# A change to a kernel

A Trainium2 kernel in Tile for eight cores. Each change is traced through the code before it is run; then its result is given, and at the end why.

## The reference

~~~python
import numpy as np
import jax
import jax.numpy as jnp
def _softmax(x, axis=-1):
    return jax.nn.softmax(x, axis=axis)
def _gelu(x):
    return jax.nn.gelu(x, approximate=True)
def _silu(x):
    return jax.nn.silu(x)
def _sigmoid(x):
    return jax.nn.sigmoid(x)
def _layernorm(x, axis=-1, eps=1e-05):
    m = jnp.mean(x, axis=axis, keepdims=True)
    v = jnp.var(x, axis=axis, keepdims=True)
    return (x - m) / jnp.sqrt(v + eps)
def _scatter_add(tgt, idx, src, axis=0):
    return tgt.at[idx].add(src)
def _segment_sum(src, seg, n):
    return jax.ops.segment_sum(src, seg, n)
kernel_name = 'mk_adj_preln_d2_adj_r2_2b9f6e'
def setup_float32(seed: int=0):
    np.random.seed(seed)
    _w = jnp.asarray
    def _rec_inputs():
        import jax
        import jax.numpy as jnp
        _gk = jax.random.key(0)
        x = -0.0005963 + 1.001 * jax.random.normal(jax.random.fold_in(_gk, 1), (3327, 256), jnp.float32)
        _a = jax.random.bernoulli(jax.random.fold_in(_gk, 2), 0.00480914, (3327, 3327))
        _a = jnp.logical_or(_a, jnp.swapaxes(_a, -1, -2))
        _a = jnp.logical_or(_a, jnp.eye(3327, dtype=bool))
        _af = _a.astype(jnp.float32)
        adj = _af
        return (x, adj)
    x, adj = _rec_inputs()
    def _L0_gnn_setup():
        import jax, jax.numpy as jnp
        import numpy as np
        N = 3072
        D_IN = 256
        D_OUT = 256
        DENSITY = 0.005
        key = jax.random.key(0)
        ks = jax.random.split(key, 12)
        x = jax.random.normal(ks[0], (N, D_IN), dtype=jnp.float32)
        adj_a = (jax.random.uniform(ks[1], (N, N)) < DENSITY).astype(jnp.float32)
        adj_b = (jax.random.uniform(ks[2], (N, N)) < DENSITY).astype(jnp.float32)
        W_sa = jax.random.normal(ks[3], (D_IN, D_OUT), dtype=jnp.float32) * (1.414 / np.sqrt(D_IN + D_OUT))
        a_sa = jax.random.normal(ks[4], (1, 2 * D_OUT), dtype=jnp.float32) * (1.414 / np.sqrt(1 + 2 * D_OUT))
        stdv = 1.0 / np.sqrt(D_OUT)
        W_gcnb = jax.random.uniform(ks[5], (D_IN, D_OUT), minval=-stdv, maxval=stdv, dtype=jnp.float32)
        b_gcnb = jax.random.uniform(ks[6], (D_OUT,), minval=-stdv, maxval=stdv, dtype=jnp.float32)
        s = 1.0 / np.sqrt(2 * D_IN)
        Wa = jax.random.uniform(ks[7], (1, 2 * D_IN), minval=-s, maxval=s, dtype=jnp.float32)
        ba = jax.random.uniform(ks[8], (1,), minval=-s, maxval=s, dtype=jnp.float32)
        Wb = jax.random.uniform(ks[9], (1, 2 * D_IN), minval=-s, maxval=s, dtype=jnp.float32)
        bb = jax.random.uniform(ks[10], (1,), minval=-s, maxval=s, dtype=jnp.float32)
        return {'x': x, 'adj_a': adj_a, 'adj_b': adj_b, 'W_sa': W_sa, 'a_sa': a_sa, 'W_gcnb': W_gcnb, 'b_gcnb': b_gcnb, 'Wa': Wa, 'ba': ba, 'Wb': Wb, 'bb': bb}
    _L0_gnn_all = _L0_gnn_setup()
    _L0_gnn_in = {k: v for k, v in _L0_gnn_all.items() if k in ('W_sa', 'a_sa', 'W_gcnb', 'b_gcnb', 'Wa', 'ba', 'Wb', 'bb')}
    del _L0_gnn_all
    def _L1_gnn_setup():
        import jax, jax.numpy as jnp
        import numpy as np
        N = 8192
        D_IN = 256
        D_OUT = 256
        AVG_DEG = 32.0
        key = jax.random.key(0)
        k1, k2, k3, k4 = jax.random.split(key, 4)
        p = AVG_DEG / N
        adjacency = (jax.random.uniform(k1, (N, N)) < p).astype(jnp.float32)
        adjacency = jnp.maximum(adjacency, adjacency.T)
        node_degree = jnp.sum(adjacency, axis=1, keepdims=True) + 1.0
        x = jax.random.normal(k2, (N, D_IN), dtype=jnp.float32)
        W = jax.random.normal(k3, (D_IN, D_OUT), dtype=jnp.float32) * (1.0 / np.sqrt(D_IN))
        b = jax.random.normal(k4, (D_OUT,), dtype=jnp.float32) * 0.01
        return {'x': x, 'adjacency': adjacency, 'node_degree': node_degree, 'W': W, 'b': b}
    _L1_gnn_all = _L1_gnn_setup()
    _L1_gnn_in = {k: v for k, v in _L1_gnn_all.items() if k in ('W', 'b')}
    del _L1_gnn_all
    return {'x': x, 'adj': adj, 'L0_gnn_W_sa': _L0_gnn_in['W_sa'], 'L0_gnn_a_sa': _L0_gnn_in['a_sa'], 'L0_gnn_W_gcnb': _L0_gnn_in['W_gcnb'], 'L0_gnn_b_gcnb': _L0_gnn_in['b_gcnb'], 'L0_gnn_Wa': _L0_gnn_in['Wa'], 'L0_gnn_ba': _L0_gnn_in['ba'], 'L0_gnn_Wb': _L0_gnn_in['Wb'], 'L0_gnn_bb': _L0_gnn_in['bb'], 'L1_gnn_W': _L1_gnn_in['W'], 'L1_gnn_b': _L1_gnn_in['b']}
def reference_float32(x, adj, L0_gnn_W_sa, L0_gnn_a_sa, L0_gnn_W_gcnb, L0_gnn_b_gcnb, L0_gnn_Wa, L0_gnn_ba, L0_gnn_Wb, L0_gnn_bb, L1_gnn_W, L1_gnn_b):
    import jax
    import jax.numpy as jnp
    def _L0_gnn_ref(x, adj_a, adj_b, W_sa, a_sa, W_gcnb, b_gcnb, Wa, ba, Wb, bb):
        import jax, jax.numpy as jnp
        import numpy as np
        N = 3072
        D_IN = 256
        D_OUT = 256
        DENSITY = 0.005
        type_sum_a = adj_a @ x
        type_sum_b = adj_b @ x
        attn_a = jax.nn.sigmoid(jnp.concatenate([type_sum_a, x], axis=1) @ Wa.T + ba)
        attn_b = jax.nn.sigmoid(jnp.concatenate([type_sum_b, x], axis=1) @ Wb.T + bb)
        h = x @ W_sa
        Hd = h.shape[1]
        s_left = h @ a_sa[0, :Hd]
        s_right = h @ a_sa[0, Hd:]
        scores = s_left[:, None] + s_right[None, :]
        e = jnp.where(adj_a != 0, jnp.exp(-jax.nn.leaky_relu(scores, 0.01)), 0.0)
        attn = e / (jnp.sum(e, axis=1, keepdims=True) + 1e-05)
        x_a = attn @ h
        x_b = adj_b @ (x @ W_gcnb) + b_gcnb
        return jax.nn.sigmoid(attn_a * x_a + attn_b * x_b)
    def _L1_gnn_ref(x, adjacency, node_degree, W, b):
        import jax, jax.numpy as jnp
        import numpy as np
        N = 8192
        D_IN = 256
        D_OUT = 256
        AVG_DEG = 32.0
        n = adjacency.shape[0]
        a_hat = adjacency + jnp.eye(n, dtype=adjacency.dtype)
        dinv = jax.lax.rsqrt(node_degree)
        a_norm = dinv * a_hat * dinv
        pooled = a_norm @ x + x
        return jax.nn.relu(pooled @ W + b)
    deg = jnp.maximum((adj != 0).astype(jnp.float32).sum(-1), 1.0)
    h = jnp.maximum(_layernorm(x, axis=-1), 0.0)
    x = x + _L0_gnn_ref(h, adj, adj, L0_gnn_W_sa, L0_gnn_a_sa, L0_gnn_W_gcnb, L0_gnn_b_gcnb, L0_gnn_Wa, L0_gnn_ba, L0_gnn_Wb, L0_gnn_bb)
    h = jnp.maximum(_layernorm(x, axis=-1), 0.0)
    x = x + _L1_gnn_ref(h, adj, deg[..., None], L1_gnn_W, L1_gnn_b)
    return x
_drawn_inputs = setup_float32
def setup_float32(seed=0):
    import zlib
    import numpy as np
    out = dict(_drawn_inputs(seed))
    spreads = {}
    factors = {'L0_gnn_W_sa': 29.143,
     'L0_gnn_a_sa': 60.307,
     'L0_gnn_b_gcnb': 52.572,
     'L0_gnn_Wa': 4.933,
     'L1_gnn_b': 8.0}
    for name, (base, spread) in spreads.items():
        noise = np.random.default_rng([zlib.crc32(name.encode()), seed]).standard_normal(out[name].shape)
        drawn = base * np.exp(spread * noise) if base else spread * noise
        out[name] = jnp.asarray(drawn.astype(out[name].dtype))
    for name, factor in factors.items():
        out[name] = (out[name] * factor).astype(out[name].dtype)
    return out
def setup_inputs():
    return {k: jnp.asarray(v).astype(jnp.bfloat16) for k, v in setup_float32(0).items()}
def reference(**inputs):
    out = reference_float32(**{k: v.astype(jnp.float32) for k, v in inputs.items()})
    return jax.tree.map(lambda v: v.astype(jnp.bfloat16), out)
~~~

## The kernel

This version passes the check below.

~~~python
from concourse import mybir
import concourse.bass as bass
from concourse.masks import make_identity
BF = mybir.dt.bfloat16
F32 = mybir.dt.float32
U16 = mybir.dt.uint16
ALU = mybir.AluOpType
ACT = mybir.ActivationFunctionType
N = 3327
D = 256
R = 416
HX = 262
CH = [(0, 128), (128, 128), (256, 128), (384, 32)]
H1 = 256
W2 = R - H1
EPS = 1e-5
BIG = 32768.0
def input_shard_spec():
    return {}
def kernel(tc, ins, outs):
    with tc.sbuf_pool(name="sb", bufs=1) as sb, tc.psum_pool(name="ps", bufs=1) as ps, tc.manual_schedule():
        def group(name, w):
            return [sb.tile([128, 8, w], BF, name=f"{name}{c}", tag=f"{name}{c}") for c in range(3)] + [
                sb.tile([128, 2, w], BF, name=f"{name}3", tag=f"{name}3")]
        hg, h2g, og = group("hg", HX), group("h2g", D), group("og", D)
        with tc.collective(replica_groups=[list(range(8))], shared_outs=[t[:] for t in hg + h2g + og], sems=12) as cc:
            body(tc, ins, outs, sb, ps, cc, hg, h2g, og)
        out = outs[0]
        sp, act = tc.nc.sync, tc.nc.scalar
        for c in range(3):
            sp.dma_start(out=out[0:7 * R, :].rearrange("(r l) f -> l r f", l=R)[c * 128:(c + 1) * 128],
                         in_=og[c][:, 0:7, :])
            act.dma_start(out=out[2911 + c * 128:2911 + (c + 1) * 128, :], in_=og[c][:, 7, :])
        for r in range(8):
            o = r * R + 384 - (r == 7)
            act.dma_start(out=out[o:o + 32, :].rearrange("(t p) f -> p t f", t=2),
                          in_=og[3][r * 16:(r + 1) * 16, :, :])
def body(tc, ins, outs, sb, ps, cc, hg, h2g, og):
    nc = tc.nc
    x, adj = ins["x"], ins["adj"]
    pe, dve, act, pool, sp = nc.tensor, nc.vector, nc.scalar, nc.gpsimd, nc.sync
    def S(shape, dt, name, tag=None):
        return sb.tile(shape, dt, name=name, tag=tag or name)
    def P(shape, dt, tag, bufs=1):
        return ps.tile(shape, dt, name=f"p_{tag}", tag=tag, bufs=bufs)
    def TR(shape, dt=F32):
        return P(shape, dt, "tr", 3)
    pid = sp.partition_id()
    base = nc.s_assert_within(sp.snap(pid * R - (pid + 1) // 8), 0, N - R,
                               skip_runtime_bounds_check_because="pid is in range(8)")
    rows = S([12, 128], BF, "rows")
    act.dma_start(out=rows[0:4, :], in_=ins["L0_gnn_a_sa"][0, :].rearrange("(q p) -> q p", p=128))
    wsa = S([128, 2, D], BF, "wsa")
    act.dma_start(out=wsa[:], in_=ins["L0_gnn_W_sa"].rearrange("(k p) o -> p k o", p=128))
    act.dma_start(out=rows[4:8, :], in_=ins["L0_gnn_Wa"][0, :].rearrange("(q p) -> q p", p=128))
    act.dma_start(out=rows[8:12, :], in_=ins["L0_gnn_Wb"][0, :].rearrange("(q p) -> q p", p=128))
    dum = S([1, 1], F32, "dum")
    dve.memset(dum[:], 0.0)
    act.activation(dum[:], dum[:], ACT.Exp)
    xo = S([128, 4, D], BF, "xo")
    sp.dma_start(out=xo[:, 0:3, :], in_=x[bass.ds(base, 384), :].rearrange("(c p) f -> p c f", p=128))
    sp.dma_start(out=xo[:32, 3, :], in_=x[bass.ds(base + 384, 32), :])
    A = [S([104, 4, 832], BF, f"A{b}") for b in range(4)]
    for b in range(4):
        segs = [(0, 832 * b, 832)] if b < 3 else [(0, 2496, 416), (417, 2912, 415)]
        for o, s, n in segs:
            sp.dma_start(out=A[b][:, :, o:o + n],
                         in_=adj[bass.ds(base, R), s:s + n].rearrange("(c p) f -> p c f", p=104))
    wb = S([128, 2, 258], BF, "wb")
    sp.dma_start(out=wb[:, :, 0:D], in_=ins["L0_gnn_W_gcnb"].rearrange("(k p) o -> p k o", p=128))
    brow = S([1, 258], BF, "brow")
    sp.dma_start(out=brow[:, 0:D], in_=ins["L0_gnn_b_gcnb"][:].rearrange("(a f) -> a f", a=1))
    sp.dma_start(out=brow[:, D:D + 1], in_=ins["L0_gnn_ba"][:].rearrange("(a f) -> a f", a=1))
    sp.dma_start(out=brow[:, D + 1:D + 2], in_=ins["L0_gnn_bb"][:].rearrange("(a f) -> a f", a=1))
    w1 = S([128, 2, D], BF, "w1")
    sp.dma_start(out=w1[:], in_=ins["L1_gnn_W"].rearrange("(k p) o -> p k o", p=128))
    b1bc = S([128, D], BF, "b1bc")
    sp.dma_start(out=b1bc[:], in_=ins["L1_gnn_b"][:].partition_broadcast(128))
    ident = S([128, 128], BF, "ident")
    make_identity(nc, ident[:])
    identf = S([128, 128], F32, "identf")
    make_identity(nc, identf[:])
    ones = S([128, 1], BF, "ones")
    pool.memset(ones[:], 1.0)
    onesf = S([128, 1], F32, "onesf")
    pool.memset(onesf[:], 1.0)
    one_row = S([1, 128], BF, "one_row")
    pool.memset(one_row[:], 1.0)
    zrow = S([1, 512], BF, "zrow")
    pool.memset(zrow[:], 0.0)
    mhalf = S([128, 1], F32, "mhalf")
    pool.memset(mhalf[:], -0.5)
    hx = S([128, 4, HX], BF, "hx")
    pool.memset(hx[:, :, D:D + 2], 1.0)
    pool.memset(A[3][:, :, R:R + 1], 0.0)
    def zero_bank(t):
        pe.matmul(t, zrow[:, 0:128], zrow[:], start=True, stop=False, skip_group_check=True)
    rt = TR([128, 12], BF)
    pe.transpose(rt[:], rows[:], ident[:12, :12])
    rc = S([128, 12], BF, "rc")
    dve.tensor_copy(rc[:], rt[:])
    wT = S([128, 2, D], BF, "wT")
    wtp = TR([128, 2, D], BF)
    for oc in range(2):
        for k in range(2):
            pe.transpose(wtp[:, oc, k * 128:(k + 1) * 128], wsa[:, k, oc * 128:(oc + 1) * 128], ident[:])
    dve.tensor_copy(wT[:], wtp[:])
    abc = S([128, 4, 128], BF, "abc")
    dve.tensor_copy(abc[:], rc[:, 0:4].unsqueeze(2).to_broadcast([128, 4, 128]))
    vps = TR([128, 2, D])
    for s in range(2):
        for oc in range(2):
            pe.matmul(vps[:, s, :], abc[:, 2 * s + oc, :], wT[:, oc, :], start=(oc == 0), stop=(oc == 1))
    vbc = S([128, 2, D], F32, "vbc")
    act.copy(vbc[:], vps[:])
    dve.tensor_copy(wb[:, :, D], rc[:, 4:6])
    dve.tensor_copy(wb[:, :, D + 1], rc[:, 8:10])
    wg = S([128, 2, 2], BF, "wg")
    dve.tensor_copy(wg[:, :, 0], rc[:, 6:8])
    dve.tensor_copy(wg[:, :, 1], rc[:, 10:12])
    xn = S([128, 4, D], F32, "xn")
    scr = S([128, D], F32, "scr")
    st = S([128, 4, 6], F32, "st")
    mv = S([128, 4, 2], F32, "mv")
    rstd = S([128, 4], F32, "rstd")
    nmr = S([128, 4], F32, "nmr")
    sl = S([128, 4], F32, "sl")
    sr = S([128, 4], F32, "sr")
    ve = S([128, 4], F32, "ve")
    def norm_stats(c):
        n = CH[c][1]
        dve.bn_stats(st[:n, c, :], xo[:n, c, :])
        dve.bn_aggr(mv[:n, c, :], st[:n, c, :])
        dve.tensor_scalar(ve[:n, c:c + 1], mv[:n, c, 1:2], EPS, None, op0=ALU.add)
        pool.tensor_tensor(rstd[:n, c:c + 1], ve[:n, c:c + 1], mhalf[:n, :], op=ALU.pow)
    def norm_apply(c):
        n = CH[c][1]
        cs = slice(c, c + 1)
        dve.scalar_tensor_tensor(nmr[:n, cs], mv[:n, c, 0:1], -1.0, rstd[:n, cs], op0=ALU.mult, op1=ALU.mult)
        act.activation(hx[:n, c, 0:D], xo[:n, c, :], ACT.Relu, bias=nmr[:n, cs], scale=rstd[:n, cs])
        dve.tensor_scalar(xn[:n, c, :], xo[:n, c, :], rstd[:n, cs], nmr[:n, cs], op0=ALU.mult, op1=ALU.add)
        dve.scalar_tensor_tensor(scr[:n, :], xn[:n, c, :], 0.0, vbc[:n, 1, :], op0=ALU.max, op1=ALU.mult,
                                 accum_out=sr[:n, cs])
        dve.tensor_scalar(hx[:n, c, D + 2:D + 4].bitcast(F32), sr[:n, cs], -0.99, None, op0=ALU.mult)
        act.activation(hx[:n, c, D + 4:D + 6].bitcast(F32), sr[:n, cs], ACT.Exp, scale=-0.01)
    norm_stats(0)
    norm_stats(1)
    norm_apply(0)
    norm_stats(2)
    norm_apply(1)
    norm_stats(3)
    norm_apply(2)
    norm_apply(3)
    def bcast(cc, dst, src, c, sem):
        if c < 3:
            inc = cc.remote_dma_broadcast_einops(dst[c][:].bitcast(U16), src[:, c, :].bitcast(U16), remote_sem=sem,
                                                 repeat="R p f -> S p R f")
        else:
            inc = cc.remote_dma_broadcast_einops(dst[3][:].bitcast(U16).rearrange("p t f -> p (t f)"),
                                                 src[:32, 3, :].bitcast(U16),
                                                 remote_sem=sem, repeat="R (t p) f -> S (R p) (t f)",
                                                 sizes=dict(t=2))
        cc.wait_inc(sem, inc, acquire=[dst[c][:]])
    sems = cc.sems
    for c in range(4):
        bcast(cc, hg, hx, c, sems[c])
    prs = {}
    for b in range(4):
        for c in range(3):
            prs[(b, c)] = [(2 * b, c), (2 * b + 1, c)]
    prs[(None, 3)] = [(0, 3), (1, 3)]
    Ar = S([104, 4, 2, 8, 16], BF, "Ar")
    def gather_rem(b):
        src = A[b][:].rearrange("i c (r l) -> i c r l", l=R)
        for t in range(2):
            lo = 384 + 16 * t
            pool.tensor_copy(Ar[:, :, t, 2 * b:2 * b + 2, :], src[:, :, :, lo:lo + 16])
    adjT, mT = {}, {}
    def transp(key, eng):
        b, _ = key
        tp = TR([128, 2, 512], BF)
        for k, (r, c) in enumerate(prs[key]):
            for ci in range(4):
                if c < 3:
                    off = (r % 2) * R + c * 128
                    src = A[b][:, ci, off:off + 128]
                else:
                    src = Ar[:, ci, r, :, :].rearrange("i r l -> i (r l)")
                pe.transpose(tp[:, k, ci * 104:(ci + 1) * 104], src, ident[:104, :104])
        at = S([128, 2, R], BF, f"adjT{b}_{c}")
        if eng is act:
            act.copy(at[:], tp[:, :, 0:R])
        else:
            dve.tensor_copy(at[:], tp[:, :, 0:R])
        mt = S([128, 2, R], BF, f"mT{b}_{c}")
        dve.tensor_scalar(mt[:], at[:], 0.0, -BIG, op0=ALU.is_equal, op1=ALU.mult)
        adjT[key], mT[key] = at, mt
    cu = S([128, 4], F32, "cu")
    sln = S([128, R], F32, "sln")
    def left_scores():
        for c, (o, n) in enumerate(CH):
            dve.scalar_tensor_tensor(scr[:n, :], xn[:n, c, :], 0.0, vbc[:n, 0, :], op0=ALU.max, op1=ALU.mult,
                                     accum_out=sl[:n, c:c + 1])
        slp = TR([128, R])
        slb = S([128, 4, 128], F32, "slb")
        for c, (o, n) in enumerate(CH):
            dve.tensor_copy(slb[:n, c, :], sl[:n, c:c + 1].to_broadcast([n, 128]))
            pe.matmul(slp[:, o:o + n], slb[:n, c, :], identf[:n, :n], start=True, stop=True)
        act.mul(sln[:], slp[:], -0.99)
        for c, (o, n) in enumerate(CH):
            act.activation(cu[:n, c:c + 1], sl[:n, c:c + 1], ACT.Exp, scale=0.01)
    hT = S([128, 2, R], BF, "hT")
    def own_hT():
        tp = TR([128, 2, 512], BF)
        for d in range(2):
            for c, (o, n) in enumerate(CH):
                pe.transpose(tp[:, d, o:o + n], hx[:n, c, d * 128:(d + 1) * 128], ident[:n, :n])
        act.copy(hT[:], tp[:, :, 0:R])
    bank = {}
    for t in ("A1", "A2", "E2"):
        bank[t] = P([128, 512], F32, t)
        zero_bank(bank[t][:])
    for i in range(3):
        transp((0, i), act)
    left_scores()
    own_hT()
    engs = [act, dve, act, dve, act, act, dve, act, dve]
    i = 0
    for b in range(1, 4):
        for c in range(3):
            transp((b, c), engs[i])
            i += 1
    for b in range(4):
        gather_rem(b)
    transp((None, 3), act)
    seq = [(b, c) for c in range(3) for b in range(4)] + [(None, 3)]
    hv = [S([128, 8, 258], BF, f"hv{c}", f"A{c}") for c in range(3)] + [S([128, 2, 258], BF, "hv3")]
    A1 = bank["A1"][:].rearrange("p (d n) -> p d n", d=2)
    A2 = bank["A2"][:, 0:2 * W2].rearrange("p (d n) -> p d n", d=2)
    E1 = [P([128, 512], F32, f"E1{c}") for c in range(2)]
    E2 = bank["E2"][:, 0:2 * W2].rearrange("p (d n) -> p d n", d=2)
    T2 = bank["E2"][:, 2 * W2:3 * W2]
    e1, e2 = {}, {}
    def weights(s, lo, n, store):
        key = seq[s]
        w = sb.tile([128, 2, n], F32, name="w", tag=f"w{lo}", bufs=3)
        for k, (r, c) in enumerate(prs[key]):
            dve.scalar_tensor_tensor(w[:, k, :], sln[:, lo:lo + n], hg[c][:, r, D + 2:D + 4].bitcast(F32),
                                     mT[key][:, k, lo:lo + n], op0=ALU.add, op1=ALU.min)
        e = sb.tile([128, 2, n], BF, name="e", tag=f"e{lo}", bufs=6 if lo == 0 else 11)
        act.activation(e[:], w[:], ACT.Exp)
        store[s] = e
    def values(s):
        for r, c in prs[seq[s]]:
            pool.tensor_scalar(hv[c][:, r, :], hg[c][:, r, 0:258], hg[c][:, r, D + 4:D + 6].bitcast(F32), 1.0,
                               op0=ALU.mult, op1=ALU.mult)
    def agg_a(s, dst, lo, n):
        key = seq[s]
        for k, (r, c) in enumerate(prs[key]):
            for d in range(2):
                pe.matmul(dst[:, d, :], hg[c][:, r, d * 128:(d + 1) * 128], adjT[key][:, k, lo:lo + n],
                          start=False, stop=False, skip_group_check=True)
    def agg_e1(s):
        for k, (r, c) in enumerate(prs[seq[s]]):
            for i in range(2):
                pe.matmul(E1[i][:, 0:258], e1[s][:, k, i * 128:(i + 1) * 128], hv[c][:, r, :],
                          start=(s == 0 and k == 0), stop=(s == 12 and k == 1))
    def agg_e2(s):
        for k, (r, c) in enumerate(prs[seq[s]]):
            for d in range(2):
                pe.matmul(E2[:, d, :], hv[c][:, r, d * 128:(d + 1) * 128], e2[s][:, k, :],
                          start=False, stop=False, skip_group_check=True)
    def sum_e2(ss):
        g = 0
        for s in ss:
            for k, (r, c) in enumerate(prs[seq[s]]):
                pe.matmul(T2[32 * g:32 * g + 1, :], hv[c][:, r, D:D + 1], e2[s][:, k, :],
                          start=False, stop=False, skip_group_check=True, tile_position=(0, 32 * g))
                g += 1
    AT = S([128, 2, R], BF, "AT")
    x05 = S([128, 4, D], F32, "x05")
    t1 = S([128, 4, D], F32, "t1")
    g = S([128, 4, 2], F32, "g")
    ET = S([128, 2, R], BF, "ET")
    x1 = S([128, 4, D], F32, "x1")
    y = S([128, 4, D], F32, "y")
    h2 = S([128, 4, D], BF, "h2")
    st2 = S([128, 4, 6], F32, "st2")
    mv2 = S([128, 4, 2], F32, "mv2")
    ve2 = S([128, 4], F32, "ve2")
    rs2 = S([128, 4], F32, "rs2")
    nm2 = S([128, 4], F32, "nm2")
    ca = S([128, 4], F32, "ca")
    def gcn_branch(c):
        o, n = CH[c]
        xb = TR([128, 258])
        for d in range(2):
            pe.matmul(xb[:n, :], AT[:, d, o:o + n], wb[:, d, :], start=(d == 0), stop=False, skip_group_check=True)
        pe.matmul(xb[:n, :], one_row[:, :n], brow[:], start=False, stop=False, skip_group_check=True)
        for d in range(2):
            pe.matmul(xb[:n, D:D + 2], hT[:, d, o:o + n], wg[:, d, :], start=False, stop=(d == 1),
                      skip_group_check=True)
        act.activation(g[:n, c, :], xb[:n, D:D + 2], ACT.Tanh, scale=0.5)
        dve.tensor_scalar(g[:n, c, :], g[:n, c, :], 0.5, 0.5, op0=ALU.mult, op1=ALU.add)
        dve.tensor_scalar(t1[:n, c, :], xb[:n, 0:D], g[:n, c, 1:2], None, op0=ALU.mult)
    def gate(c, total):
        n = CH[c][1]
        cs = slice(c, c + 1)
        dve.scalar_tensor_tensor(ca[:n, cs], cu[:n, cs], EPS, total, op0=ALU.mult, op1=ALU.add)
        dve.reciprocal(ca[:n, cs], ca[:n, cs])
        dve.tensor_tensor(ca[:n, cs], g[:n, c, 0:1], ca[:n, cs], op=ALU.mult)
    def attn_branch(c):
        o, n = CH[c]
        cs = slice(c, c + 1)
        xa = TR([128, D])
        for d in range(2):
            pe.matmul(xa[:n, :], ET[:, d, o:o + n], wsa[:, d, :], start=(d == 0), stop=(d == 1))
        dve.scalar_tensor_tensor(y[:n, c, :], xa[:n, :], ca[:n, cs], t1[:n, c, :], op0=ALU.mult, op1=ALU.add)
        act.activation(y[:n, c, :], y[:n, c, :], ACT.Tanh, scale=0.5)
    def norm2(c):
        n = CH[c][1]
        cs = slice(c, c + 1)
        dve.scalar_tensor_tensor(x1[:n, c, :], y[:n, c, :], 0.5, x05[:n, c, :], op0=ALU.mult, op1=ALU.add)
        dve.bn_stats(st2[:n, c, :], x1[:n, c, :])
        dve.bn_aggr(mv2[:n, c, :], st2[:n, c, :])
        dve.tensor_scalar(ve2[:n, cs], mv2[:n, c, 1:2], EPS, None, op0=ALU.add)
        pool.tensor_tensor(rs2[:n, cs], ve2[:n, cs], mhalf[:n, :], op=ALU.pow)
    def norm2_apply(c):
        n = CH[c][1]
        cs = slice(c, c + 1)
        dve.scalar_tensor_tensor(nm2[:n, cs], mv2[:n, c, 0:1], -1.0, rs2[:n, cs], op0=ALU.mult, op1=ALU.mult)
        act.activation(h2[:n, c, :], x1[:n, c, :], ACT.Relu, bias=nm2[:n, cs], scale=rs2[:n, cs])
        bcast(cc, h2g, h2, c, sems[4 + c])
    LAG = 3
    n2 = 0
    for s in range(13 + LAG):
        if s < 13:
            weights(s, 0, H1, e1)
            values(s)
            agg_a(s, A1, 0, H1)
        if s == 12:
            act.copy(AT[:, :, 0:H1], A1)
        if s >= 4 and n2 < 9:
            weights(n2, H1, W2, e2)
            n2 += 1
        if s >= LAG:
            agg_e1(s - LAG)
    pool.tensor_scalar(x05[:, 0:2, :], xo[:, 0:2, :], 0.5, 1.0, op0=ALU.add, op1=ALU.mult)
    esb = S([128, 2, D], BF, "esb")
    act.copy(esb[:, 0, :], E1[0][:, 0:D])
    dve.tensor_copy(esb[:, 1, :], E1[1][:, 0:D])
    gcn_branch(0)
    gcn_branch(1)
    for c in range(2):
        gate(c, E1[c][:, D:D + 1])
    def a2e2(s):
        if s < 13:
            agg_a(s, A2, H1, W2)
        if s >= LAG:
            agg_e2(s - LAG)
            if (s - LAG) % 2 == 1:
                sum_e2([s - LAG - 1, s - LAG])
            elif s - LAG == 12:
                sum_e2([12])
    for s in range(2):
        a2e2(s)
    for c in range(2):
        tp = TR([128, 2, 128], BF)
        for d in range(2):
            pe.transpose(tp[:, d, :], esb[:, c, d * 128:(d + 1) * 128], ident[:])
        if c == 0:
            act.copy(ET[:, :, 0:128], tp[:])
        else:
            dve.tensor_copy(ET[:, :, 128:256], tp[:])
    for s in range(2, 5):
        a2e2(s)
    attn_branch(0)
    attn_branch(1)
    weights(9, H1, W2, e2)
    norm2(0)
    norm2(1)
    weights(10, H1, W2, e2)
    for s in range(5, 10):
        a2e2(s)
    norm2_apply(0)
    norm2_apply(1)
    pool.tensor_scalar(x05[:, 2:3, :], xo[:, 2:3, :], 0.5, 1.0, op0=ALU.add, op1=ALU.mult)
    pool.tensor_scalar(x05[:32, 3:4, :], xo[:32, 3:4, :], 0.5, 1.0, op0=ALU.add, op1=ALU.mult)
    weights(11, H1, W2, e2)
    weights(12, H1, W2, e2)
    for s in range(10, 13):
        a2e2(s)
    act.copy(AT[:, :, H1:R], A2)
    for s in range(13, 13 + LAG):
        a2e2(s)
    t2s = S([128, W2], F32, "t2s")
    act.copy(ET[:, :, H1:R], E2)
    dve.tensor_copy(t2s[:], T2)
    gcn_branch(2)
    gcn_branch(3)
    for c in (2, 3):
        o, n = CH[c]
        tcol = TR([128, 1])
        pe.matmul(tcol[:n, :], t2s[:, o - H1:o - H1 + n], onesf[:], start=True, stop=True)
        gate(c, tcol[:n, :])
    attn_branch(2)
    attn_branch(3)
    dp = TR([128, 512])
    zero_bank(dp[:])
    for q in range(0, 13, 2):
        gi = 0
        for s in seq[q:q + 2]:
            for k in range(2):
                pe.matmul(dp[32 * gi:32 * gi + 1, 0:R], ones[:], mT[s][:, k, :], start=False, stop=False,
                          skip_group_check=True, tile_position=(0, 32 * gi))
                gi += 1
    norm2(2)
    norm2(3)
    norm2_apply(2)
    norm2_apply(3)
    degr = S([128, R], F32, "degr")
    act.mul(degr[:], dp[:, 0:R], 1.0 / BIG)
    deg = S([128, 4], F32, "deg")
    dinv = S([128, 4], F32, "dinv")
    deg1 = S([128, 4], F32, "deg1")
    dg = S([128, 4, 128], BF, "dg")
    dcol = TR([128, 4])
    for c, (o, n) in enumerate(CH):
        pe.matmul(dcol[:n, c:c + 1], degr[:, o:o + n], onesf[:], start=True, stop=True)
    for c, (o, n) in enumerate(CH):
        cs = slice(c, c + 1)
        dve.tensor_scalar(deg[:n, cs], dcol[:n, cs], 26.0 * 128.0, 1.0, op0=ALU.add, op1=ALU.max)
        dve.reciprocal(dinv[:n, cs], deg[:n, cs])
        dve.tensor_scalar(deg1[:n, cs], deg[:n, cs], 1.0, None, op0=ALU.add)
        pool.tensor_scalar(dg[:n, c, :n], ident[:n, :n], deg1[:n, cs], 1.0, op0=ALU.mult, op1=ALU.mult)
    CT = S([128, 2, R], BF, "CT")
    ob = S([128, 4, D], BF, "ob")
    z = S([128, 4, D], F32, "z", "xn")
    HALF = [(0, H1), (H1, R)]
    C = [[P([128, 512], F32, t) for t in tt] for tt in (("A1", "E10"), ("E11", "A2"))]
    def agg2(hf, s, k, start=False, stop=False):
        lo, hi = HALF[hf]
        r, c = prs[seq[s]][k]
        for d in range(2):
            pe.matmul(C[hf][d][:, 0:hi - lo], h2g[c][:, r, d * 128:(d + 1) * 128], adjT[seq[s]][:, k, lo:hi],
                      start=start, stop=stop, skip_group_check=True)
    def own2(hf):
        lo, hi = HALF[hf]
        for c in (2 * hf, 2 * hf + 1):
            o, n = CH[c]
            for d in range(2):
                pe.matmul(C[hf][d][:, o - lo:o - lo + n], h2[:n, c, d * 128:(d + 1) * 128], dg[:n, c, :n],
                          start=False, stop=False, skip_group_check=True)
    for s in range(8):
        for k in range(2):
            for hf in range(2):
                agg2(hf, s, k, start=(s == 0 and k == 0))
    own2(0)
    own2(1)
    for hf, (lo, hi) in enumerate(HALF):
        for s in range(8, 13):
            for k in range(2):
                agg2(hf, s, k, stop=(s == 12))
        act.copy(CT[:, 0, lo:hi], C[hf][0][:, 0:hi - lo])
        dve.tensor_copy(CT[:, 1, lo:hi], C[hf][1][:, 0:hi - lo])
        if hf == 0:
            continue
        for c in range(4):
            o, n = CH[c]
            zp = TR([128, D])
            for d in range(2):
                pe.matmul(zp[:n, :], CT[:, d, o:o + n], w1[:, d, :], start=(d == 0), stop=(d == 1))
            dve.scalar_tensor_tensor(z[:n, c, :], zp[:n, :], dinv[:n, c:c + 1], b1bc[:n, :],
                                     op0=ALU.mult, op1=ALU.add)
            dve.scalar_tensor_tensor(ob[:n, c, :], z[:n, c, :], 0.0, x1[:n, c, :], op0=ALU.max, op1=ALU.add)
            bcast(cc, og, ob, c, sems[8 + c])
~~~

## The check

Each version is built for the chip and then run in the instruction-level simulator with its race detector on. The run must end, and the outputs must be finite and agree with the reference within bounds. A version can fail by a data race, a semaphore race, a deadlock, NaN or inf, wrong values, a read of memory that it has not written, or a refusal by the build. The simulator fills memory that was never written with NaN and refuses most reads of bytes that still belong to an earlier tile. Tile gives a tile its slot at its first write; tiles of one tag take their slots in the order in which the code first writes them, while other ready work may be reordered; a deadlock over slots is found when the kernel is built.

## Change 1, to the kernel above

~~~diff
--- before.py
+++ after.py
@@ -61,21 +61,27 @@
     sp.dma_start(out=xo[:, 0:3, :], in_=x[bass.ds(base, 384), :].rearrange("(c p) f -> p c f", p=128))
     sp.dma_start(out=xo[:32, 3, :], in_=x[bass.ds(base + 384, 32), :])
     A = [S([104, 4, 832], BF, f"A{b}") for b in range(4)]
-    for b in range(4):
+    pool.memset(A[3][:, :, R:R + 1], 0.0)
+    def load_adj(b):
         segs = [(0, 832 * b, 832)] if b < 3 else [(0, 2496, 416), (417, 2912, 415)]
         for o, s, n in segs:
             sp.dma_start(out=A[b][:, :, o:o + n],
                          in_=adj[bass.ds(base, R), s:s + n].rearrange("(c p) f -> p c f", p=104))
+    load_adj(0)
+    load_adj(1)
     wb = S([128, 2, 258], BF, "wb")
-    sp.dma_start(out=wb[:, :, 0:D], in_=ins["L0_gnn_W_gcnb"].rearrange("(k p) o -> p k o", p=128))
     brow = S([1, 258], BF, "brow")
-    sp.dma_start(out=brow[:, 0:D], in_=ins["L0_gnn_b_gcnb"][:].rearrange("(a f) -> a f", a=1))
-    sp.dma_start(out=brow[:, D:D + 1], in_=ins["L0_gnn_ba"][:].rearrange("(a f) -> a f", a=1))
-    sp.dma_start(out=brow[:, D + 1:D + 2], in_=ins["L0_gnn_bb"][:].rearrange("(a f) -> a f", a=1))
     w1 = S([128, 2, D], BF, "w1")
-    sp.dma_start(out=w1[:], in_=ins["L1_gnn_W"].rearrange("(k p) o -> p k o", p=128))
     b1bc = S([128, D], BF, "b1bc")
-    sp.dma_start(out=b1bc[:], in_=ins["L1_gnn_b"][:].partition_broadcast(128))
+    def late_loads():
+        load_adj(2)
+        load_adj(3)
+        sp.dma_start(out=wb[:, :, 0:D], in_=ins["L0_gnn_W_gcnb"].rearrange("(k p) o -> p k o", p=128))
+        sp.dma_start(out=brow[:, 0:D], in_=ins["L0_gnn_b_gcnb"][:].rearrange("(a f) -> a f", a=1))
+        sp.dma_start(out=brow[:, D:D + 1], in_=ins["L0_gnn_ba"][:].rearrange("(a f) -> a f", a=1))
+        sp.dma_start(out=brow[:, D + 1:D + 2], in_=ins["L0_gnn_bb"][:].rearrange("(a f) -> a f", a=1))
+        sp.dma_start(out=w1[:], in_=ins["L1_gnn_W"].rearrange("(k p) o -> p k o", p=128))
+        sp.dma_start(out=b1bc[:], in_=ins["L1_gnn_b"][:].partition_broadcast(128))
     ident = S([128, 128], BF, "ident")
     make_identity(nc, ident[:])
     identf = S([128, 128], F32, "identf")
@@ -92,7 +98,6 @@
     pool.memset(mhalf[:], -0.5)
     hx = S([128, 4, HX], BF, "hx")
     pool.memset(hx[:, :, D:D + 2], 1.0)
-    pool.memset(A[3][:, :, R:R + 1], 0.0)
     def zero_bank(t):
         pe.matmul(t, zrow[:, 0:128], zrow[:], start=True, stop=False, skip_group_check=True)
     rt = TR([128, 12], BF)
@@ -106,18 +111,13 @@
             pe.transpose(wtp[:, oc, k * 128:(k + 1) * 128], wsa[:, k, oc * 128:(oc + 1) * 128], ident[:])
     dve.tensor_copy(wT[:], wtp[:])
     abc = S([128, 4, 128], BF, "abc")
-    dve.tensor_copy(abc[:], rc[:, 0:4].unsqueeze(2).to_broadcast([128, 4, 128]))
+    act.copy(abc[:], rc[:, 0:4].unsqueeze(2).to_broadcast([128, 4, 128]))
     vps = TR([128, 2, D])
     for s in range(2):
         for oc in range(2):
             pe.matmul(vps[:, s, :], abc[:, 2 * s + oc, :], wT[:, oc, :], start=(oc == 0), stop=(oc == 1))
     vbc = S([128, 2, D], F32, "vbc")
     act.copy(vbc[:], vps[:])
-    dve.tensor_copy(wb[:, :, D], rc[:, 4:6])
-    dve.tensor_copy(wb[:, :, D + 1], rc[:, 8:10])
-    wg = S([128, 2, 2], BF, "wg")
-    dve.tensor_copy(wg[:, :, 0], rc[:, 6:8])
-    dve.tensor_copy(wg[:, :, 1], rc[:, 10:12])
     xn = S([128, 4, D], F32, "xn")
     scr = S([128, D], F32, "scr")
     st = S([128, 4, 6], F32, "st")
@@ -151,6 +151,11 @@
     norm_stats(3)
     norm_apply(2)
     norm_apply(3)
+    dve.tensor_copy(wb[:, :, D], rc[:, 4:6])
+    dve.tensor_copy(wb[:, :, D + 1], rc[:, 8:10])
+    wg = S([128, 2, 2], BF, "wg")
+    dve.tensor_copy(wg[:, :, 0], rc[:, 6:8])
+    dve.tensor_copy(wg[:, :, 1], rc[:, 10:12])
     def bcast(cc, dst, src, c, sem):
         if c < 3:
             inc = cc.remote_dma_broadcast_einops(dst[c][:].bitcast(U16), src[:, c, :].bitcast(U16), remote_sem=sem,
@@ -164,6 +169,9 @@
     sems = cc.sems
     for c in range(4):
         bcast(cc, hg, hx, c, sems[c])
+    after_sends = S([32, 2], BF, "after_sends")
+    sp.dma_start(out=after_sends[:], in_=hx[0:32, 3, D + 4:D + 6])
+    late_loads()
     prs = {}
     for b in range(4):
         for c in range(3):
@@ -220,21 +228,19 @@
     for t in ("A1", "A2", "E2"):
         bank[t] = P([128, 512], F32, t)
         zero_bank(bank[t][:])
-    for i in range(3):
-        transp((0, i), act)
+    seq = [(b, c) for b in range(4) for c in range(3)] + [(None, 3)]
+    evac = [act, act, act, dve, act, dve, act, dve, act, dve, act, dve, act]
+    def transp_step(p):
+        if p in (3, 5, 8, 11):
+            gather_rem((3, 5, 8, 11).index(p))
+        transp(seq[p], evac[p])
+    for p in range(3):
+        transp_step(p)
     left_scores()
     own_hT()
-    engs = [act, dve, act, dve, act, act, dve, act, dve]
-    i = 0
-    for b in range(1, 4):
-        for c in range(3):
-            transp((b, c), engs[i])
-            i += 1
-    for b in range(4):
-        gather_rem(b)
-    transp((None, 3), act)
-    seq = [(b, c) for c in range(3) for b in range(4)] + [(None, 3)]
-    hv = [S([128, 8, 258], BF, f"hv{c}", f"A{c}") for c in range(3)] + [S([128, 2, 258], BF, "hv3")]
+    for p in range(3, 6):
+        transp_step(p)
+    hv = [S([128, 8, 258], BF, f"hv{c}", f"A{c}" if c < 2 else None) for c in range(3)] + [S([128, 2, 258], BF, "hv3")]
     A1 = bank["A1"][:].rearrange("p (d n) -> p d n", d=2)
     A2 = bank["A2"][:, 0:2 * W2].rearrange("p (d n) -> p d n", d=2)
     E1 = [P([128, 512], F32, f"E1{c}") for c in range(2)]
@@ -243,11 +249,11 @@
     e1, e2 = {}, {}
     def weights(s, lo, n, store):
         key = seq[s]
-        w = sb.tile([128, 2, n], F32, name="w", tag=f"w{lo}", bufs=3)
+        w = sb.tile([128, 2, n], F32, name="w", tag=f"w{lo}", bufs=2)
         for k, (r, c) in enumerate(prs[key]):
             dve.scalar_tensor_tensor(w[:, k, :], sln[:, lo:lo + n], hg[c][:, r, D + 2:D + 4].bitcast(F32),
                                      mT[key][:, k, lo:lo + n], op0=ALU.add, op1=ALU.min)
-        e = sb.tile([128, 2, n], BF, name="e", tag=f"e{lo}", bufs=6 if lo == 0 else 11)
+        e = sb.tile([128, 2, n], BF, name="e", tag=f"e{lo}", bufs=6 if lo == 0 else 13)
         act.activation(e[:], w[:], ACT.Exp)
         store[s] = e
     def values(s):
@@ -334,13 +340,15 @@
     LAG = 3
     n2 = 0
     for s in range(13 + LAG):
+        if 3 <= s < 10:
+            transp_step(s + 3)
         if s < 13:
             weights(s, 0, H1, e1)
             values(s)
             agg_a(s, A1, 0, H1)
         if s == 12:
             act.copy(AT[:, :, 0:H1], A1)
-        if s >= 4 and n2 < 9:
+        if s >= 2 and n2 < 13:
             weights(n2, H1, W2, e2)
             n2 += 1
         if s >= LAG:
@@ -376,18 +384,14 @@
         a2e2(s)
     attn_branch(0)
     attn_branch(1)
-    weights(9, H1, W2, e2)
     norm2(0)
     norm2(1)
-    weights(10, H1, W2, e2)
     for s in range(5, 10):
         a2e2(s)
     norm2_apply(0)
     norm2_apply(1)
     pool.tensor_scalar(x05[:, 2:3, :], xo[:, 2:3, :], 0.5, 1.0, op0=ALU.add, op1=ALU.mult)
     pool.tensor_scalar(x05[:32, 3:4, :], xo[:32, 3:4, :], 0.5, 1.0, op0=ALU.add, op1=ALU.mult)
-    weights(11, H1, W2, e2)
-    weights(12, H1, W2, e2)
     for s in range(10, 13):
         a2e2(s)
     act.copy(AT[:, :, H1:R], A2)
@@ -438,11 +442,12 @@
     z = S([128, 4, D], F32, "z", "xn")
     HALF = [(0, H1), (H1, R)]
     C = [[P([128, 512], F32, t) for t in tt] for tt in (("A1", "E10"), ("E11", "A2"))]
+    seq2 = [(b, c) for c in range(3) for b in range(4)] + [(None, 3)]
     def agg2(hf, s, k, start=False, stop=False):
         lo, hi = HALF[hf]
-        r, c = prs[seq[s]][k]
-        for d in range(2):
-            pe.matmul(C[hf][d][:, 0:hi - lo], h2g[c][:, r, d * 128:(d + 1) * 128], adjT[seq[s]][:, k, lo:hi],
+        r, c = prs[seq2[s]][k]
+        for d in range(2):
+            pe.matmul(C[hf][d][:, 0:hi - lo], h2g[c][:, r, d * 128:(d + 1) * 128], adjT[seq2[s]][:, k, lo:hi],
                       start=start, stop=stop, skip_group_check=True)
     def own2(hf):
         lo, hi = HALF[hf]
~~~

### Trace

1. Hunks in order.
 - Loads: `A[3]` memset moves ahead of its loads; `load_adj(0)` and `load_adj(1)` run early; loads of A2, A3, `wb`, `brow`, `w1`, `b1bc` move into `late_loads`.
 - `abc` copy goes from DVE to ACT.
 - `wb[:, :, D]`, `wb[:, :, D + 1]` and `wg` copies move after `norm_apply(3)`.
 - New tile `after_sends`, one sp DMA from `hx`, then `late_loads()`.
 - `seq` becomes b-major; transposes and `gather_rem` are spread through `transp_step`; `hv2` leaves tag A2.
 - `w` bufs 3 to 2, `e256` bufs 11 to 13.
 - Loop: `transp_step(s + 3)` for s 3..9; `weights(n2, H1, ...)` from s=2 up to 13 of them; four later `weights` calls removed.
 - `agg2` uses a c-major `seq2`.

2. Is every byte of A3 still written? The memset covers column 416 of each of the four blocks. The loads cover 0..415 and 417..831. Together that is 0..831, disjoint, so exchanging memset and loads changes no value. The memset is the first write of tag A3, and no second tile uses A3.

3. Are the late-loaded tiles read before their load? `brow`, `w1` and `b1bc` are read only in `gcn_branch` and the last block, both behind `late_loads()`. `wb` now has columns 256 and 257 written by DVE, after `norm_apply(3)`, and columns 0..255 by the DMA after that. Its reader `gcn_branch` comes behind both. `wg` is bound before `gcn_branch` is called. `rc` is an SBUF tile with its own tag, so reading it later is harmless.

4. Is `act.copy(abc[:], rc[...].to_broadcast([128, 4, 128]))` legal? The input is SBUF bf16 with a zero step in the last dimension, the output is SBUF bf16, partitions 0..127 come from dim 0. ScalarE reads and writes SBUF, and values are copied exactly. Its ACT neighbours are the dummy `Exp` and `act.copy(vbc[:], vps[:])`, which needs matmuls that need `abc`, so the order is forward.

5. Can sp stall for ever on the new DMA? It reads `hx[0:32, 3, D + 4:D + 6]`, written last by the `Exp` of `norm_apply(3)`. That needs `xo` (an early sp load), `vbc` (ACT loads and PE), and the Pool `pow`. None needs A2, A3, `wb` or `brow`. The DVE copies into `wb` wait for no load. If sp had to wait for the peers' sends, those do not depend on late loads either. No cycle.

6. What does that DMA carry? `act.activation(hx[:n, c, D + 4:D + 6].bitcast(F32), ...)` writes one fp32 per row. The new line views it as two bf16 elements. The high half holds sign, exponent and seven mantissa bits, so it is finite for a finite value. The low half is mantissa bits only, and as bf16 it has exponent 255 when its bits 14..7 are all ones, about one in 256. There are 32 rows per core, 256 over eight cores, so some such pattern is more likely than not (about 63 percent). The `bcast` lines use `.bitcast(U16)`, and `values` reads only `0:258` as bf16, so no printed passing line views these bytes as bf16. A copy preserves bits, and `after_sends` is read nowhere, so outputs cannot be touched. Whether the simulator inspects a bf16 copy for NaN is not on the page. This remains an open risk of kind E.

7. Transpose schedule by hand. Before the loop p=0..5: `(0,0)`..`(0,2)`, `(1,0)`..`(1,2)`; p=3 gathers b=0, p=5 gathers b=1. In the loop s=3 gives p=6, s=5 gives p=8 with gather 2, s=8 gives p=11 with gather 3, s=9 gives p=12, the key `(None, 3)`. Gathers 0..3 have then filled rank slots 0..7 of `Ar`, both t. `evac` has 13 entries. At s=0 `weights` needs p=0, at s=9 it needs p=9, already issued, and at s=12 it needs p=12, issued at s=9. `n2` is s-2, so 0 at s=2 and 12 at s=14; all `mT` exist.

8. Slots A0 and A1. `values(0)` makes the first write of hv0, `values(1)` that of hv1. A0's readers are p=0..2 and gather 0; A1's are p=3..5 and gather 1. All are issued before the loop, so the slot waits point backward. Had hv2 stayed on A2, its first write at s=2 would precede p=6..8; the code gives it tag `hv2` (`tag or name` with None), which closes that. hv3 first appears at s=12.

9. Rotating tiles. With two `w0` slots, s=2 waits for the `Exp` of s=0, earlier on ACT. `e0` has six slots; e1[0] is last read in iteration 3 and its slot is rewritten at s=6. `e256` has thirteen slots for thirteen tiles, none reused; e2[12] is made at s=14 and read at a2e2(15). TR has three banks; each in-loop `tp` is evacuated before any later user needs its slot. The removed `weights` calls carried no explicit waits.

10. PSUM. Tags `tr`×3, A1, A2, E2, E10, E11 make eight banks. Transposes inside the loop write `tr` banks, and `has_written` clearing is limited to the written bank, as the Trainium skill's PSUM page states, so the sums in A1 and E1 survive. E1 starts at s=0, k=0 and stops at s=12, k=1, still first and last. `sum_e2` pairs use rows 0, 32, 64, 96; reordered sums give the same totals. The degree loop visits all 13 keys, two blocks of 128 each, matching 26·128.

11. `agg2` uses keys of `seq2`, the same set. s 0..7 uses chunks 0 and 1, s 8..11 chunk 2, s 12 chunk 3, each paired with its own `adjT`.

12. Space. Growth is 4128 (hv2) + 1280 (e256) + 32 − 2048 − 1280 = 2112 bytes. The visible tiles add to roughly 194.5 KB per partition: shared groups 40.2, A 26.6, adjT and mT 43.3, w and e 21.1, the rest about 63. The Trainium skill's SBUF page gives about 208 KiB usable, leaving about 18 KB. Closed.

13. Weighing. Dataflow, slots, banks and order hold on the printed lines. The riskiest slot access is hv1 in tag A1 at s=1, closed by `for p in range(3, 6): transp_step(p)` ahead of the loop. The one unclosed point is step 6, a bf16 view of fp32 mantissa bits, which fails only if a copy is checked for finiteness. The forecast is a pass, with E as the alternative.

Verdict before the run: it passes the check (chance of passing: 70 in 100).

### Result

The version produced NaN or inf.

~~~text
concourse.bass_interp.WorkerFailure: Worker process crashed during simulation: 4 (exit code 1)
Worker 4 raised bass_rust.NonfiniteError: hx_162 has 1 nan elements, 1.5625%
~~~

## Trying a fix

Step 6 found this fault. Worker 4 reports `hx_162`, the source of the `after_sends` copy: 32 rows by 2 bf16 elements make 64, and 1 NaN is 1.5625%. The repair must keep the ordering copy but read those fp32 bytes as `U16`, as `bcast` does.

~~~diff
--- before.py
+++ after.py
@@ -170,6 +170,6 @@
     for c in range(4):
         bcast(cc, hg, hx, c, sems[c])
-    after_sends = S([32, 2], BF, "after_sends")
-    sp.dma_start(out=after_sends[:], in_=hx[0:32, 3, D + 4:D + 6])
+    after_sends = S([32, 2], U16, "after_sends")
+    sp.dma_start(out=after_sends[:], in_=hx[0:32, 3, D + 4:D + 6].bitcast(U16))
     late_loads()
     prs = {}
~~~

An unsigned integer has no NaN pattern, so no mantissa half can trip the test, on core 3 or any other. The copy still reads the bytes of the last `Exp`, so `late_loads()` stays behind it on sp. The shape and the 4 bytes per partition are unchanged. The remaining risk is a second fault in the moved transposes or slots, hidden by the early stop; the trace's counts speak against one. Chance of passing: 86 in 100.

The patched version passed the check.

The run confirms that the `U16` view ends the refusal; it was not run on a chip. The patch only quiets the check: the same bytes move in the same order, so nothing of the change is given up. "must keep the ordering copy but read those fp32 bytes as `U16`" is too narrow: an F32 view of tile and source would serve as well.

## Why change 1 failed

The deciding rule comes from the message: the simulator tests an operand for finite values in the dtype it is viewed as, here the source of a plain copy whose result nobody reads. Before the change, the transfers of these columns went through `.bitcast(U16)` and the arithmetic reads through `.bitcast(F32)`, so none viewed them as bf16.

On a chip the DMA copies bits without a cast, and no printed line reads `after_sends`: only the checker objects.

The trace in hindsight. Step 6 found the cause and left it as an "open risk", resting on "Whether the simulator inspects a bf16 copy for NaN is not on the page". The check lists "NaN or inf" among the failures without limiting it to the outputs. So "`after_sends` is read nowhere, so outputs cannot be touched" answered a different question.

Step 6's own estimate, about 63 percent over 256 rows, holds on recount: one in 256 per row. Step 13 nevertheless forecast a pass, because it gave too little weight to the chance that a copy is tested for finite values. The patched version leaves the rest of the change as it was and passed, which bears out the decisions of steps 7 to 11 on order, slots and banks.

To carry over. When a change adds a copy of columns that hold fp32 values inside a bf16 tile, check that the copy uses the dtype of the stored values or an integer view. The simulator tests the operand for NaN even if nobody reads the result.
